# A change to a kernel

A Trainium2 kernel in Tile for eight cores. Each change is traced through the code before it is run; then its result is given, and at the end why.

## The inputs

From the reference program:

~~~python
kernel_name = 'mk_xattn_ffn_d1_seqx_r4_51124d'
~~~

The reference program's inputs, by name, type and shape, before any split over the cores:

~~~text
x: bfloat16 [2, 1024, 256]
ctx_1024: bfloat16 [2, 77, 256]
L0_xattn_Wq: bfloat16 [256, 256]
L0_xattn_Wkv: bfloat16 [32, 256]
L0_xattn_Wc: bfloat16 [256, 256]
L0_ffn_w1: bfloat16 [8, 1024, 256]
L0_ffn_w2: bfloat16 [8, 256, 512]
L0_ffn_router_w: bfloat16 [8, 256]
~~~

## The kernel

This version passes the check below. Lines that stand in the diff are not repeated here, as marked.

~~~python
# ... lines 1 to 5 stand in the diff
ACTF = mybir.ActivationFunctionType
AX = mybir.AxisListType
ENG = mybir.EngineType
NK = 77
C = 96
HB = [(0, 6), (6, 6), (12, 4)]
def input_shard_spec():
    return {
        "x": ("core_a", ("core_b", "hbm"), None),
        "ctx_1024": ("core_a", None, None),
        "L0_ffn_w1": (("core_a", "core_b", "hbm"), None, None),
        "L0_ffn_w2": (("core_a", "core_b", "hbm"), None, None),
    }
def kernel(tc, ins, outs):
    with (
        tc.sbuf_pool(name="sb", bufs=1) as sb,
        tc.psum_pool(name="ps", bufs=3) as ps,
        tc.psum_pool(name="ps2", bufs=4) as ps2,
        tc.psum_pool(name="ps1", bufs=1) as ps1,
        tc.manual_schedule(engines={ENG.PE, ENG.Activation, ENG.DVE, ENG.Pool, ENG.SP}),
    ):
        body(tc, ins, outs, sb, ps, ps2, ps1)
def body(tc, ins, outs, sb, ps, ps2, ps1):
    nc = tc.nc
    x, ctx = ins["x"], ins["ctx_1024"]
    Wq, Wkv, Wc = ins["L0_xattn_Wq"], ins["L0_xattn_Wkv"], ins["L0_xattn_Wc"]
    w1, w2, rw = ins["L0_ffn_w1"], ins["L0_ffn_w2"], ins["L0_ffn_router_w"]
    out = outs[0]
    groups = [list(range(8))]
    PE, ACT, DVE, POOL, SP = nc.tensor, nc.scalar, nc.vector, nc.gpsimd, nc.sync
    def pa(shape, dt=F32):
        return ps.tile(shape, dt, name="pa", tag="pa")
    def pb(shape, dt=F32):
# ... lines 39 to 48 stand in the diff
    SP.dma_start(out=wkv_sb[:], in_=Wkv[:, :])
    w1_sb = tl("w1_sb", [128, 2, 4, 256])
    SP.dma_start(out=w1_sb[:], in_=w1[0].rearrange("(g p n) d -> p g n d", g=2, p=128))
    w2_sb = tl("w2_sb", [128, 2, 512])
    SP.dma_start(out=w2_sb[:], in_=w2[0].rearrange("(k p) i -> p k i", p=128))
    wc_sb = tl("wc_sb", [128, 2, 256])
    SP.dma_start(out=wc_sb[:], in_=Wc[:, :].rearrange("(k p) d -> p k d", p=128))
    rw_sb = tl("rw_sb", [8, 256])
    SP.dma_start(out=rw_sb[:], in_=rw[:, :])
    ones_bf = tl("ones_bf", [128, 128])
    DVE.memset(ones_bf[:], 1.0)
    nones = tl("nones", [128, 1])
    DVE.memset(nones[:], -1.0)
    warm = tl("warm", [128, 1], F32)
    DVE.memset(warm[:], 0.0)
    ACT.activation(warm[:], warm[:], ACTF.Exp)
    nhalf = tl("nhalf", [128, 2], F32)
    DVE.memset(nhalf[:], -0.5)
    ident = tl("ident", [128, 128])
    POOL.affine_select(out=ident[:], in_=ones_bf[:], compare_op=ALU.is_equal, fill=0.0, base=0,
                       pattern=[[-1, 128]], channel_multiplier=1)
    hmask = tl("hmask", [96, 6, NK])
    POOL.affine_select(out=hmask[:], in_=ones_bf[:96, 0:1].unsqueeze(2).broadcast_to([96, 6, NK]),
# ... lines 72 to 111 stand in the diff
        xoT = tl("xoT", [128, 2, 256])
        t = pa([128, 2, 256], BF)
        for i in range(2):
# ... lines 115 to 173 stand in the diff
                               pattern=[[0, 17]], channel_multiplier=cm)
        utri = tl("utri", [128, 128])
        POOL.affine_select(out=utri[:], in_=ones_bf[:], compare_op=ALU.is_gt, fill=0.0, base=0,
                           pattern=[[1, 128]], channel_multiplier=-1)
# ... lines 178 to 308 stand in the diff
                for z in range(2):
                    PE.matmul(m[:, c], wc_sb[:, k, 128 * c:128 * c + 128], rwT[:, k, z],
                              start=k == 0 and z == 0, stop=k == 1 and z == 1)
# ... lines 312 to 317 stand in the diff
        srt = tl("srt", [128, 2, 8], F32)
        msk = tl("msk", [128, 2, 8])
        gs = tl("gs", [128, 2, 8], F32)
        ge = tl("ge", [128, 2, 8], F32)
        gsum = tl("gsum", [128, 2], F32)
        rgs = tl("rgs", [128, 2], F32)
        cw = tl("cw", [128, 2, 8])
        pos = tl("pos", [128, 2, 8])
        oh = tl("oh", [128, 2, 8, C])
        st2 = tl("st2", [128, 2, 6], F32)
        mv2 = tl("mv2", [128, 2, 2], F32)
        ve2 = tl("ve2", [128, 2], F32)
        rs2 = tl("rs2", [128, 2], F32)
        nb2 = tl("nb2", [128, 2], F32)
        def attn_pv(i):
            m = pb([128, 16, 17])
            first = True
            for z, n in ((0, 115), (1, 116)):
                for tr in range(5):
                    c = (4 * z + tr) if tr < 4 else 8 + z
                    if z == 0:
                        PE.matmul(m[:, 3 * tr:3 * tr + 2], pT[:n, i, c], vbd[:n, z], start=first, stop=False)
                        first = False
# ... lines 341 to 347 stand in the diff
            DVE.reciprocal(rd[:], m[:, :, 16:17])
            DVE.tensor_tensor(out=o_sb[:, i], in0=m[:, :, 0:16], in1=rd[:].broadcast_to([128, 16, 16]), op=ALU.mult)
        def attn_t(i):
            t = pb([128, 2, 128], BF)
            for k in range(2):
                PE.transpose(t[:, k, :], o_sb[:, i, 8 * k:8 * k + 8].rearrange("p a b -> p (a b)"), ident[:])
            ACT.copy(oT[:, :, 128 * i:128 * i + 128], t[:])
        def router_mm(i):
            tt = slice(128 * i, 128 * i + 128)
            g = pb([128, 8])
            for k in range(2):
                for z in range(2):
                    PE.matmul(g[:], xoT[:, k, tt], rwT[:, k, z], start=k == 0 and z == 0, stop=False)
            for k in range(2):
                for z in range(2):
# ... lines 363 to 371 stand in the diff
            DVE.tensor_scalar(out=gs[:, i], in0=g[:], scalar1=srt[:, i, 0:1], scalar2=None, op0=ALU.subtract)
        def pos_mm(i):
            p = pb([128, 8])
            if i:
                PE.matmul(p[:], ones_bf[:], msk[:, 0], start=True, stop=False)
# ... lines 377 to 391 stand in the diff
            DVE.tensor_tensor(
                out=oh[:, i, 4 * hf:4 * hf + 4], in0=iota[:, 4 * hf:4 * hf + 4],
                in1=pos[:, i, 4 * hf:4 * hf + 4].unsqueeze(2).broadcast_to([128, 4, C]), op=ALU.is_equal)
        def gates(i):
            ACT.activation(ge[:, i], gs[:, i], ACTF.Exp, scale=rs2[:, i:i + 1], accum_out=gsum[:, i:i + 1])
        def gates_n(i):
            DVE.reciprocal(rgs[:, i:i + 1], gsum[:, i:i + 1])
# ... lines 399 to 433 stand in the diff
        for j in range(4):
            s = pa([128, 2, 2 * C])
            for db in range(2):
# ... lines 437 to 443 stand in the diff
        def gate_up(u):
            q, j = units[u]
            s = pa([128, 2, 2, C])
            for gu in range(2):
                for e in range(2):
                    for k in range(2):
                        c0 = 256 * gu + 128 * k
                        PE.matmul(s[:, gu, e], wall[q][:, 2 * j + e, c0:c0 + 128], xs[:, j, k, C * e:C * e + C],
                                  start=k == 0, stop=k == 1)
            gl = tl("gl", [128, 2, C], bufs=3)
            ACT.activation(gl[:], s[:, 0], ACTF.Silu)
            yy = tl("yy", [128, 2, C], bufs=3)
            DVE.tensor_tensor(out=yy[:], in0=s[:, 1], in1=gl[:], op=ALU.mult)
            ybuf[u] = yy
        def down(u):
            q, j = units[u]
            for e in range(2):
                PE.matmul(yt[j][:, e], ybuf[u][:, e], wall[q][:, 2 * j + e, 512:768],
                          start=q == 0 and e == 0, stop=q == 3 and e == 1)
        cs = tl("cs", [C, 8], F32)
        cwT = tl("cwT", [C, 8, 256])
        def combine_weights():
            m = pa([C, 8])
            for e in range(8):
                for i in range(2):
                    PE.matmul(m[:, e:e + 1], oh[:, i, e], cw[:, i, e:e + 1], start=i == 0, stop=i == 1)
            DVE.tensor_copy(cs[:], m[:])
        def combine_matrix(j):
            t = pa([C, 2, 256], BF)
# ... lines 473 to 508 stand in the diff
~~~

## The check

Each version is built for the chip and then run in the instruction-level simulator with its race detector on. The run must end, and the outputs must be finite and agree with the reference within bounds. A version can fail by a data race, a semaphore race, a deadlock, NaN or inf, wrong values, a read of memory that it has not written, or a refusal by the build. The simulator fills memory that was never written with NaN and refuses most reads of bytes that still belong to an earlier tile. Tile gives a tile its slot at its first write; tiles of one tag take their slots in the order in which the code first writes them, while other ready work may be reordered; a deadlock over slots is found when the kernel is built.

## Change 1, to the kernel above

~~~diff
--- before.py
+++ after.py
@@ -1,5 +1,6 @@
 import concourse.bass as bass
 from concourse import mybir
+from concourse.libnrt import PhysicalAddress, get_dma_mask_from_physical, logical_to_physical_core_id
 BF = mybir.dt.bfloat16
 F32 = mybir.dt.float32
 ALU = mybir.AluOpType
@@ -39,10 +40,10 @@
         return ps2.tile(shape, dt, name="pb", tag="pb")
     def tl(name, shape, dt=BF, **kw):
         return sb.tile(shape, dt, name=name, **kw)
+    wq_sb = tl("wq_sb", [128, 2, 256])
+    SP.dma_start(out=wq_sb[:], in_=Wq[:, :].rearrange("(k p) d -> p k d", p=128))
     ctx_sb = tl("ctx_sb", [NK, 256])
-    SP.dma_start(out=ctx_sb[:], in_=ctx[0])
-    wq_sb = tl("wq_sb", [128, 2, 256])
-    ACT.dma_start(out=wq_sb[:], in_=Wq[:, :].rearrange("(k p) d -> p k d", p=128))
+    ACT.dma_start(out=ctx_sb[:], in_=ctx[0])
     xo_sb = tl("xo_sb", [128, 2, 256])
     SP.dma_start(out=xo_sb[:], in_=x[0].rearrange("(p n) d -> p n d", p=128))
     wkv_sb = tl("wkv_sb", [32, 256])
@@ -72,40 +73,42 @@
                        compare_op=ALU.is_ge, fill=0.0, base=0, pattern=[[-16, 6], [0, NK]], channel_multiplier=1)
     POOL.affine_select(out=hmask[:], in_=hmask[:], compare_op=ALU.is_ge, fill=0.0, base=15,
                        pattern=[[16, 6], [0, NK]], channel_multiplier=-1)
-    kbd = tl("kbd", [102, 6, NK])
-    POOL.affine_select(out=kbd[96:102], in_=nones[96:102].unsqueeze(2).broadcast_to([6, 6, NK]),
-                       compare_op=ALU.is_equal, fill=0.0, base=0, pattern=[[-1, 6], [0, NK]], channel_multiplier=1)
+    kbd = tl("kbd", [103, 6, NK])
+    POOL.affine_select(out=kbd[96:103], in_=nones[96:103].unsqueeze(2).broadcast_to([7, 6, NK]),
+                       compare_op=ALU.is_equal, fill=0.0, base=-1, pattern=[[-1, 6], [0, NK]], channel_multiplier=1)
     kbdf = kbd[:].rearrange("p a b -> p (a b)")
     pid = DVE.partition_id()
-    mst = tl("mst", [128, 2, 3, 102])
+    mst = tl("mst", [128, 2, 3, 104])
     DVE.memset(mst[:], 0.0)
-    qa = tl("qa", [102, 3, 256])
+    DVE.memset(mst[:, :, :, 96:97], 1.0)
+    qa = tl("qa", [103, 3, 256])
     DVE.memset(qa[64:96, 2], 0.0)
+    DVE.memset(qa[96:97, :, 128:256], 1.0)
     rep = tl("rep", [NK, 3, NK])
-    DVE.tensor_copy(rep[:], ident[:NK, :NK].unsqueeze(1).broadcast_to([NK, 3, NK]))
     repf = rep[:].rearrange("p a b -> p (a b)")
+    fill_ps = ps1.tile([128, 512], F32, name="fill", tag="px")
+    def fill(n, cols=512):
+        for _ in range(n):
+            PE.matmul(fill_ps[:, :cols], ones_bf[:], ones_bf[:].unsqueeze(1).broadcast_to([128, 4, 128])
+                      .rearrange("p a b -> p a b")[:, :cols // 128], start=True, stop=True)
     allr = tl("allr", [128, 8, 2, 256])
     wloc = tl("wloc", [NK, 1], F32)
     wall8 = tl("wall8", [NK, 8], F32)
     wp = [tl(f"wp{q}", [128, 6, 128]) for q in range(4)]
     wall = [tl(f"wall{q}", [128, 8, 768]) for q in range(4)]
     with tc.collective(replica_groups=groups, shared_outs=[w[:] for w in wall] + [allr[:], wall8[:]], sems=7) as cc:
+        fill(4)
         t = pa([128, 2, 128], BF)
         for k in range(2):
             PE.transpose(t[:, k, 0:NK], ctx_sb[:, 128 * k:128 * k + 128], ident[:NK, :NK])
         ctxT = tl("ctxT", [128, 2, NK])
-        DVE.tensor_copy(ctxT[:], t[:, :, 0:NK])
+        ACT.copy(ctxT[:], t[:, :, 0:NK])
+        fill(1, 256)
         wqj = tl("wqj", [128, 2, 256])
         wqm = tl("wqm", [128, 2], F32)
-        ACT.activation(wqj[:, 0], wq_sb[:, 0], ACTF.Copy, scale=-1.0 / 256, accum_out=wqm[:, 0:1])
-        DVE.tensor_scalar(out=wqj[:, 1], in0=wq_sb[:, 1], scalar1=-1.0 / 256, scalar2=None, op0=ALU.mult,
-                          op1=ALU.add, accum_out=wqm[:, 1:2])
-        t = pa([128, 2, 256], BF)
-        for db in range(2):
-            for k in range(2):
-                PE.transpose(t[:, db, 128 * k:128 * k + 128], wq_sb[:, k, 128 * db:128 * db + 128], ident[:])
-        wqT = tl("wqT", [128, 2, 256])
-        ACT.copy(wqT[:], t[:])
+        for k in range(2):
+            DVE.tensor_scalar(out=wqj[:, k], in0=wq_sb[:, k], scalar1=-1.0 / 256, scalar2=None, op0=ALU.mult,
+                              op1=ALU.add, accum_out=wqm[:, k:k + 1])
         wqc = tl("wqc", [128, 2, 256])
         for k in range(2):
             DVE.tensor_scalar(out=wqc[:, k], in0=wq_sb[:, k], scalar1=wqm[:, k:k + 1], scalar2=None, op0=ALU.add)
@@ -115,59 +118,62 @@
             for k in range(2):
                 PE.transpose(t[:, k, 128 * i:128 * i + 128], xo_sb[:, i, 128 * k:128 * k + 128], ident[:])
         ACT.copy(xoT[:], t[:])
-        m = pb([128, 2, NK])
-        for db in range(2):
-            for k in range(2):
-                PE.matmul(m[:, db, :], wqc[:, k, 128 * db:128 * db + 128], ctxT[:, k, :], start=k == 0, stop=k == 1)
-        kq = tl("kq", [128, 2, NK])
-        ACT.copy(kq[:], m[:])
         st1 = tl("st1", [128, 2, 6], F32)
         mv1 = tl("mv1", [128, 2, 2], F32)
         ve1 = tl("ve1", [128, 2], F32)
         rs1 = tl("rs1", [128, 2], F32)
-        for i in range(2):
-            DVE.bn_stats(out=st1[:, i], in_=xo_sb[:, i])
+        DVE.bn_stats(out=st1[:, 0], in_=xo_sb[:, 0])
+        m = pb([128, 2, NK])
+        for db in range(2):
+            for k in range(2):
+                PE.matmul(m[:, db, :], wqc[:, k, 128 * db:128 * db + 128], ctxT[:, k, :], start=k == 0, stop=k == 1)
+        kq = tl("kq", [128, 2, NK])
+        DVE.tensor_copy(kq[:], m[:])
+        fill(1, 256)
+        sc = pb([128, 2, NK])
+        for i in range(2):
+            for k in range(2):
+                PE.matmul(sc[:, i], xoT[:, k, 128 * i:128 * i + 128], kq[:, k, :], start=k == 0, stop=k == 1)
+        smx = tl("smx", [128, 2], F32)
+        eq = tl("eq", [128, 2, NK])
+        ties = tl("ties", [128, 2], F32)
+        rtb = tl("rtb", [128, 2])
+        DVE.bn_stats(out=st1[:, 1], in_=xo_sb[:, 1])
+        DVE.tensor_reduce(out=smx[:], in_=sc[:], axis=AX.X, op=ALU.max)
         for i in range(2):
             DVE.bn_aggr(out=mv1[:, i], in_=st1[:, i])
+        for i in range(2):
+            DVE.tensor_scalar(out=eq[:, i], in0=sc[:, i], scalar1=smx[:, i:i + 1], scalar2=None, op0=ALU.is_equal,
+                              op1=ALU.add, accum_out=ties[:, i:i + 1])
         DVE.tensor_scalar(out=ve1[:].unsqueeze(2), in0=mv1[:, :, 1:2], scalar1=1e-5, scalar2=None, op0=ALU.add)
         POOL.tensor_tensor(out=rs1[:], in0=ve1[:], in1=nhalf[:], op=ALU.pow)
+        with nc.allow_low_precision(reason="reciprocals of small counts"):
+            DVE.reciprocal(rtb[:], ties[:])
         t = pa([128, 2, 32], BF)
         for k in range(2):
             PE.transpose(t[:, k, :], wkv_sb[:, 128 * k:128 * k + 128], ident[:32, :32])
         wkvT = tl("wkvT", [128, 2, 32])
         wkrep = tl("wkrep", [128, 2, 6, 16])
         ACT.copy(wkrep[:], t[:, :, 0:16].unsqueeze(2).broadcast_to([128, 2, 6, 16]))
-        ACT.copy(wkvT[:], t[:])
-        sc = pb([128, 2, NK])
-        for i in range(2):
-            for k in range(2):
-                PE.matmul(sc[:, i], xoT[:, k, 128 * i:128 * i + 128], kq[:, k, :], start=k == 0, stop=k == 1)
-        smx = tl("smx", [128, 2], F32)
-        eq = tl("eq", [128, 2, NK])
-        ties = tl("ties", [128, 2], F32)
-        rtb = tl("rtb", [128, 2])
-        DVE.tensor_reduce(out=smx[:], in_=sc[:], axis=AX.X, op=ALU.max)
-        for i in range(2):
-            DVE.tensor_scalar(out=eq[:, i], in0=sc[:, i], scalar1=smx[:, i:i + 1], scalar2=None, op0=ALU.is_equal,
-                              op1=ALU.add, accum_out=ties[:, i:i + 1])
-        with nc.allow_low_precision(reason="reciprocals of small counts"):
-            DVE.reciprocal(rtb[:], ties[:])
+        t2 = pa([128, 2, 256], BF)
+        for db in range(2):
+            for k in range(2):
+                PE.transpose(t2[:, db, 128 * k:128 * k + 128], wq_sb[:, k, 128 * db:128 * db + 128], ident[:])
         mk = pb([96, NK])
         for k in range(2):
             PE.matmul(mk[:], wkrep[:, k].rearrange("p a b -> p (a b)"), ctxT[:, k, :], start=k == 0, stop=k == 1)
         ksb = tl("ksb", [96, NK])
+        wqT = tl("wqT", [128, 2, 256])
+        ACT.copy(wqT[:], t2[:])
         ACT.copy(ksb[:], mk[:])
-        POOL.tensor_tensor(out=kbd[0:96], in0=ksb[:].unsqueeze(1).broadcast_to([96, 6, NK]), in1=hmask[:], op=ALU.mult)
-        xn = tl("xn", [128, 2, 256])
-        for i in range(2):
-            DVE.tensor_scalar(out=xn[:, i], in0=xo_sb[:, i], scalar1=mv1[:, i, 0:1], scalar2=rs1[:, i:i + 1],
-                              op0=ALU.subtract, op1=ALU.mult)
+        ACT.copy(wkvT[:], t[:])
         mw = pb([NK, 1])
         for i in range(2):
             PE.matmul(mw[:], eq[:, i], rtb[:, i:i + 1], start=i == 0, stop=i == 1)
         ACT.copy(wloc[:], mw[:])
         cc.remote_dma_broadcast_einops(wall8[:], wloc[:], remote_sem=cc.sems[6], repeat="R p f -> S p (R f)")
         cc.wait_inc(cc.sems[6], 16, acquire=[wall8[:]])
+        POOL.tensor_tensor(out=kbd[0:96], in0=ksb[:].unsqueeze(1).broadcast_to([96, 6, NK]), in1=hmask[:], op=ALU.mult)
         hm2 = tl("hm2", [116, 2, 2, 17])
         for z, s, b0, cm in ((0, 0, 76, -1), (0, 1, -77, 1), (1, 0, 38, -1), (1, 1, -39, 1)):
             POOL.affine_select(out=hm2[:, z, s], in_=ones_bf[:116, 0:17], compare_op=ALU.is_ge, fill=0.0, base=b0,
@@ -178,131 +184,157 @@
         iota = tl("iota", [128, 8, C])
         POOL.iota(iota[:], pattern=[[0, 8], [1, C]], base=1, channel_multiplier=0,
                   allow_small_or_imprecise_dtypes=True)
-        t = pa([128, 2, 256], BF)
-        for i in range(2):
-            for k in range(2):
-                PE.transpose(t[:, k, 128 * i:128 * i + 128], xn[:, i, 128 * k:128 * k + 128], ident[:])
-        xnT = tl("xnT", [128, 2, 256])
-        DVE.tensor_copy(xnT[:], t[:])
         mv = pb([NK, 16])
         for k in range(2):
             PE.matmul(mv[:], ctxT[:, k, :], wkvT[:, k, 16:32], start=k == 0, stop=k == 1)
+        xn = tl("xn", [128, 2, 256])
+        xnT = tl("xnT", [128, 2, 256])
+        def normed(i):
+            DVE.tensor_scalar(out=xn[:, i], in0=xo_sb[:, i], scalar1=mv1[:, i, 0:1], scalar2=rs1[:, i:i + 1],
+                              op0=ALU.subtract, op1=ALU.mult)
+            t = pa([128, 2, 128], BF)
+            for k in range(2):
+                PE.transpose(t[:, k, :], xn[:, i, 128 * k:128 * k + 128], ident[:])
+            ACT.copy(xnT[:, :, 128 * i:128 * i + 128], t[:])
+        def queries(i):
+            tt = slice(128 * i, 128 * i + 128)
+            m = pa([96, 3, 128])
+            for b in range(3):
+                n = 96 if b < 2 else 64
+                for k in range(2):
+                    PE.matmul(m[:n, b], wqT[:, k, 96 * b:96 * b + n], xnT[:, k, tt], start=k == 0, stop=k == 1)
+            return m
+        def q_store(i, m):
+            tt = slice(128 * i, 128 * i + 128)
+            ACT.copy(qa[0:96, 0:2, tt], m[:, 0:2])
+            ACT.copy(qa[0:64, 2, tt], m[0:64, 2])
         w2v = w2_sb[:].rearrange("p k (i q) -> p k q i", q=4)
-        def weights(q):
+        def weights_t(q):
             t = pa([128, 6, 128], BF)
             for g in range(2):
                 for k in range(2):
                     PE.transpose(t[:, 2 * g + k, :], w1_sb[:, g, q, 128 * k:128 * k + 128], ident[:])
             for k in range(2):
                 PE.transpose(t[:, 4 + k, :], w2v[:, k, q, :], ident[:])
+            return t
+        def weights_s(q, t):
             ACT.copy(wp[q][:], t[:])
             cc.remote_dma_broadcast_einops(wall[q][:], wp[q][:].rearrange("p a b -> p (a b)"),
                                            remote_sem=cc.sems[q], repeat="R p f -> S p R f")
-        m0 = pa([96, 2, 256])
-        for b in range(2):
-            for k in range(2):
-                PE.matmul(m0[:, b], wqT[:, k, 96 * b:96 * b + 96], xnT[:, k, :], start=k == 0, stop=k == 1)
-        m1 = pa([64, 256])
-        for k in range(2):
-            PE.matmul(m1[:], wqT[:, k, 192:256], xnT[:, k, :], start=k == 0, stop=k == 1)
-        ACT.copy(qa[0:96, 0:2], m0[:])
+        fill(2)
+        normed(0)
+        normed(1)
+        fill(1, 256)
+        q0 = queries(0)
+        q_store(0, q0)
+        q1 = queries(1)
         wk = tl("wk", [NK, 1], F32)
         mkc = tl("mkc", [NK, 1], F32)
-        mk25 = tl("mk25", [NK, 1], F32)
         dmask = tl("dmask", [NK, NK])
-        v18 = tl("v18", [NK, 18])
+        v17 = tl("v17", [NK, 17])
+        vbd = tl("vbd", [116, 2, 2, 17])
         off = (pid // 4) * 4
+        DVE.tensor_copy(rep[:], ident[:NK, :NK].unsqueeze(1).broadcast_to([NK, 3, NK]))
         DVE.tensor_reduce(out=wk[:], in_=wall8[:, bass.ds(off, 4)], axis=AX.X, op=ALU.add)
         DVE.tensor_scalar(out=mkc[:], in0=wk[:], scalar1=0.0, scalar2=-1e30, op0=ALU.is_equal, op1=ALU.mult)
         DVE.tensor_scalar(out=dmask[:], in0=ident[:NK, :NK], scalar1=mkc[:], scalar2=None, op0=ALU.mult)
-        DVE.tensor_copy(qa[0:64, 2], m1[:])
         pT = tl("pT", [116, 2, 11, 128])
+        rm = {}
+        def rowmax_mm(i, b):
+            nh = HB[b][1]
+            m = pb([128, 6, NK])
+            rm[i, b] = m
+            mm = m[:, 0:nh].rearrange("p a b -> p (a b)")
+            if i:
+                PE.matmul(mm, qa[0:97, b, 128:256], kbdf[0:97, 0:NK * nh], start=True, stop=True)
+            else:
+                PE.matmul(mm, qa[0:96, b, 0:128], kbdf[0:96, 0:NK * nh], start=True, stop=False)
+        def rowmax_mask(b):
+            nh = HB[b][1]
+            PE.matmul(rm[0, b][:, 0:nh], ones_bf[:NK, :], dmask[:].unsqueeze(1).broadcast_to([NK, nh, NK]),
+                      start=False, stop=True)
         def rowmax(i, b):
-            h0, nh = HB[b]
-            m = pb([128, 6, NK])
-            mm = m[:, 0:nh].rearrange("p a b -> p (a b)")
-            PE.matmul(mm, qa[0:96, b, 128 * i:128 * i + 128], kbdf[0:96, 0:NK * nh], start=True, stop=False)
-            PE.matmul(m[:, 0:nh], ones_bf[:NK, :], dmask[:].unsqueeze(1).broadcast_to([NK, nh, NK]),
-                      start=False, stop=True)
-            DVE.tensor_reduce(out=mst[:, i, b, 96:96 + nh], in_=m[:, 0:nh], axis=AX.X, op=ALU.max)
+            nh = HB[b][1]
+            DVE.tensor_reduce(out=mst[:, i, b, 97:97 + nh], in_=rm[i, b][:, 0:nh], axis=AX.X, op=ALU.max)
         def rowmax_t(i):
-            t = pa([102, 3, 128], BF)
+            t = pa([103, 3, 128], BF)
             for b in range(3):
-                PE.transpose(t[:, b, :], mst[:, i, b], ident[:])
-            ACT.copy(qa[96:102, :, 128 * i:128 * i + 128], t[96:102])
+                PE.transpose(t[:, b, :], mst[:, i, b, 0:103], ident[:])
+            ACT.copy(qa[96:103, :, 128 * i:128 * i + 128], t[96:103])
         def chunk(s, i, b, col, n):
             PE.matmul(s[:n], kbdf[:, col:col + n], qa[:, b, 128 * i:128 * i + 128], start=True, stop=True)
-        def probs_a(i):
+        def probs(i, z):
             s = pa([128, 4, 128])
-            for tr in range(4):
-                chunk(s[:, tr], i, tr // 2, 231 * (tr % 2), 115)
-            ACT.activation(pT[:115, i, 0:4], s[:115], ACTF.Exp, scale=0.25, bias=bab[:115, 0:1])
-        def probs_b(i):
-            s = pa([128, 4, 128])
-            for tr in range(4):
-                chunk(s[:, tr], i, tr // 2, 231 * (tr % 2) + 115, 116)
-            ACT.activation(pT[:116, i, 4:8], s[:116], ACTF.Exp, scale=0.25, bias=bab[:116, 1:2])
-        def probs_c(i):
-            s = pa([128, 3, 128])
-            chunk(s[:, 0], i, 2, 0, 115)
-            chunk(s[:, 1], i, 2, 115, 116)
-            chunk(s[:, 2], i, 2, 231, 77)
-            ACT.activation(pT[:115, i, 8], s[:115, 0], ACTF.Exp, scale=0.25, bias=bab[:115, 0:1])
-            ACT.activation(pT[:116, i, 9], s[:116, 1], ACTF.Exp, scale=0.25, bias=bab[:116, 1:2])
-            ACT.activation(pT[:NK, i, 10], s[:NK, 2], ACTF.Exp, scale=0.25, bias=mk25[:])
+            if z < 2:
+                n = 115 + z
+                for tr in range(4):
+                    chunk(s[:, tr], i, tr // 2, 231 * (tr % 2) + 115 * z, n)
+                ACT.activation(pT[:n, i, 4 * z:4 * z + 4], s[:n], ACTF.Exp, scale=0.25)
+            else:
+                for c, (col, n) in enumerate(((0, 115), (115, 116), (231, 77))):
+                    chunk(s[:, c], i, 2, col, n)
+                ACT.activation(pT[:115, i, 8], s[:115, 0], ACTF.Exp, scale=0.25)
+                ACT.activation(pT[:116, i, 9], s[:116, 1], ACTF.Exp, scale=0.25)
+                ACT.activation(pT[:NK, i, 10], s[:NK, 2], ACTF.Exp, scale=0.25)
+        rowmax_mm(0, 0)
+        t = pb([128, NK])
+        PE.matmul(t[:], ones_bf[:NK, :], dmask[:], start=True, stop=True)
+        rowmax_mask(0)
+        ACT.copy(kbd[96:97], t[96:97].unsqueeze(1).broadcast_to([1, 6, NK]))
+        q_store(1, q1)
         rowmax(0, 0)
+        rowmax_mm(0, 1)
+        rowmax_mask(1)
         rowmax(0, 1)
+        rowmax_mm(0, 2)
+        rowmax_mask(2)
         rowmax(0, 2)
-        weights(0)
-        DVE.tensor_scalar(out=v18[:, 0:16], in0=mv[:], scalar1=wk[:], scalar2=None, op0=ALU.mult)
-        DVE.tensor_copy(v18[:, 16:17], wk[:])
-        DVE.tensor_scalar(out=mk25[:], in0=mkc[:], scalar1=0.25, scalar2=None, op0=ALU.mult)
-        DVE.tensor_copy(v18[:, 17:18], mk25[:])
-        vr = pa([128, 2, 18])
-        PE.matmul(vr[:115, 0], repf[:, 0:115], v18[:], start=True, stop=True)
-        PE.matmul(vr[:116, 1], repf[:, 115:231], v18[:], start=True, stop=True)
+        w0 = weights_t(0)
+        weights_s(0, w0)
+        rowmax_mm(1, 0)
         rowmax(1, 0)
-        bab = tl("bab", [116, 2], F32)
-        vbd = tl("vbd", [116, 2, 2, 17])
+        rowmax_t(0)
+        rowmax_mm(1, 1)
+        rowmax(1, 1)
+        rowmax_mm(1, 2)
+        rowmax(1, 2)
+        probs(0, 0)
+        w1t = weights_t(1)
+        DVE.tensor_scalar(out=v17[:, 0:16], in0=mv[:], scalar1=wk[:], scalar2=None, op0=ALU.mult)
+        DVE.tensor_copy(v17[:, 16:17], wk[:])
+        probs(0, 1)
+        weights_s(1, w1t)
+        rowmax_t(1)
+        probs(0, 2)
+        vr = pb([128, 2, 17])
+        PE.matmul(vr[:115, 0], repf[:, 0:115], v17[:], start=True, stop=True)
+        PE.matmul(vr[:116, 1], repf[:, 115:231], v17[:], start=True, stop=True)
         for z, n in ((0, 115), (1, 116)):
-            ACT.copy(bab[:n, z:z + 1], vr[:n, z, 17:18])
-        rowmax_t(0)
-        rowmax(1, 1)
-        rowmax(1, 2)
-        for z, n in ((0, 115), (1, 116)):
-            DVE.tensor_tensor(out=vbd[:n, z], in0=vr[:n, z, 0:17].unsqueeze(1).broadcast_to([n, 2, 17]),
+            DVE.tensor_tensor(out=vbd[:n, z], in0=vr[:n, z].unsqueeze(1).broadcast_to([n, 2, 17]),
                               in1=hm2[:n, z], op=ALU.mult)
-        weights(1)
-        probs_a(0)
-        probs_b(0)
-        rowmax_t(1)
-        probs_c(0)
-        probs_a(1)
-        probs_b(1)
-        probs_c(1)
-        px = ps1.tile([128, 2, 256], F32, name="px", tag="px")
-        x2 = tl("x2", [128, 2, 256], F32)
         rwm = tl("rwm", [8, 1], F32)
         rwj = tl("rwj", [8, 256])
         DVE.tensor_scalar(out=rwj[:], in0=rw_sb[:], scalar1=-1.0 / 256, scalar2=None, op0=ALU.mult, op1=ALU.add,
                           accum_out=rwm[:])
+        t = pa([128, 2, 256], BF)
+        for db in range(2):
+            for k in range(2):
+                PE.transpose(t[:, db, 128 * k:128 * k + 128], wc_sb[:, k, 128 * db:128 * db + 128], ident[:])
+        wcT = tl("wcT", [128, 2, 256])
+        DVE.tensor_copy(wcT[:], t[:])
         rwc = tl("rwc", [8, 256], F32)
         DVE.tensor_scalar(out=rwc[:], in0=rw_sb[:], scalar1=rwm[:], scalar2=None, op0=ALU.add)
         rwhl = tl("rwhl", [8, 2, 256])
         DVE.tensor_copy(rwhl[:, 0], rwc[:])
         DVE.tensor_tensor(out=rwhl[:, 1], in0=rwc[:], in1=rwhl[:, 0], op=ALU.subtract)
+        probs(1, 0)
         t = pb([128, 2, 2, 8], BF)
         for z in range(2):
             for k in range(2):
                 PE.transpose(t[:, k, z, :], rwhl[:, z, 128 * k:128 * k + 128], ident[:8, :8])
         rwT = tl("rwT", [128, 2, 2, 8])
         DVE.tensor_copy(rwT[:], t[:])
-        t = pb([128, 2, 256], BF)
-        for db in range(2):
-            for k in range(2):
-                PE.transpose(t[:, db, 128 * k:128 * k + 128], wc_sb[:, k, 128 * db:128 * db + 128], ident[:])
-        wcT = tl("wcT", [128, 2, 256])
-        DVE.tensor_copy(wcT[:], t[:])
+        probs(1, 1)
         m = pb([128, 2, 8])
         for c in range(2):
             for k in range(2):
@@ -312,6 +344,9 @@
         gw = tl("gw", [128, 2, 2, 8])
         DVE.tensor_copy(gw[:, :, 0], m[:])
         DVE.tensor_tensor(out=gw[:, :, 1], in0=m[:], in1=gw[:, :, 0], op=ALU.subtract)
+        probs(1, 2)
+        px = [None, None]
+        x2 = tl("x2", [128, 2, 256], F32)
         o_sb = tl("o_sb", [128, 2, 16, 16])
         oT = tl("oT", [128, 2, 256])
         xb = tl("xb", [128, 2, 256])
@@ -341,7 +376,7 @@
                     else:
                         for s in range(2):
                             PE.matmul(m[:, 3 * tr + 1 + s], pT[:n, i, c], vbd[:n, z, s], start=False, stop=False)
-            PE.matmul(m[:, 15], pT[:NK, i, 10], v18[:, 0:17], start=False, stop=True)
+            PE.matmul(m[:, 15], pT[:NK, i, 10], v17[:], start=False, stop=True)
             return m
         def attn_norm(i, m):
             rd = tl("rd", [128, 16, 1], F32, bufs=2)
@@ -363,9 +398,10 @@
                     PE.matmul(g[:], oT[:, k, tt], gw[:, k, z], start=False, stop=k == 1 and z == 1)
             return g
         def residual(i):
-            PE.matmul(px[:, i], ident[:], xo_sb[:, i], start=True, stop=False)
-            for k in range(2):
-                PE.matmul(px[:, i], oT[:, k, 128 * i:128 * i + 128], wcT[:, k, :], start=False, stop=k == 1)
+            px[i] = ps1.tile([128, 256], F32, name="px", tag="px") if i == 0 else pb([128, 256])
+            PE.matmul(px[i][:], ident[:], xo_sb[:, i], start=True, stop=False)
+            for k in range(2):
+                PE.matmul(px[i][:], oT[:, k, 128 * i:128 * i + 128], wcT[:, k, :], start=False, stop=k == 1)
         def top2(i, g):
             DVE.max(out=srt[:, i], in_=g[:])
             DVE.tensor_scalar(out=msk[:, i], in0=g[:], scalar1=srt[:, i, 1:2], scalar2=None, op0=ALU.is_ge)
@@ -377,15 +413,17 @@
             PE.matmul(p[:], utri[:], msk[:, i], start=i == 0, stop=True)
             return p
         def stats2(i):
-            DVE.bn_stats(out=st2[:, i], in_=px[:, i])
+            DVE.bn_stats(out=st2[:, i], in_=px[i][:])
             DVE.bn_aggr(out=mv2[:, i], in_=st2[:, i])
             DVE.tensor_scalar(out=ve2[:, i:i + 1], in0=mv2[:, i, 1:2], scalar1=1e-5, scalar2=None, op0=ALU.add)
             POOL.tensor_tensor(out=rs2[:, i:i + 1], in0=ve2[:, i:i + 1], in1=nhalf[:, 0:1], op=ALU.pow)
         def apply2(i):
             DVE.scalar_tensor_tensor(out=nb2[:, i:i + 1], in0=mv2[:, i, 0:1], scalar=-1.0, in1=rs2[:, i:i + 1],
                                      op0=ALU.mult, op1=ALU.mult)
-            ACT.activation(xb[:, i], px[:, i], ACTF.Identity, scale=rs2[:, i:i + 1], bias=nb2[:, i:i + 1])
-            ACT.copy(x2[:, i], px[:, i])
+            ACT.activation(xb[:, i], px[i][:], ACTF.Identity, scale=rs2[:, i:i + 1], bias=nb2[:, i:i + 1])
+        def apply2_dve(i):
+            DVE.tensor_scalar(out=xb[:, i], in0=px[i][:], scalar1=mv2[:, i, 0:1], scalar2=rs2[:, i:i + 1],
+                              op0=ALU.subtract, op1=ALU.mult)
         def positions(i, p):
             DVE.scalar_tensor_tensor(out=pos[:, i], in0=p[:], scalar=1.0, in1=msk[:, i], op0=ALU.add, op1=ALU.mult)
         def onehot(i, hf):
@@ -399,35 +437,37 @@
             DVE.tensor_scalar(out=cw[:, i], in0=ge[:, i], scalar1=rgs[:, i:i + 1], scalar2=None, op0=ALU.mult)
         m = attn_pv(0)
         attn_norm(0, m)
-        weights(2)
+        w2t = weights_t(2)
         attn_t(0)
+        weights_s(2, w2t)
         g0 = router_mm(0)
         residual(0)
         m = attn_pv(1)
         top2(0, g0)
+        p0 = pos_mm(0)
         stats2(0)
-        p0 = pos_mm(0)
+        attn_norm(1, m)
         positions(0, p0)
-        attn_norm(1, m)
-        weights(3)
+        w3t = weights_t(3)
         attn_t(1)
         g1 = router_mm(1)
         residual(1)
+        weights_s(3, w3t)
         onehot(0, 0)
-        onehot(0, 1)
+        top2(1, g1)
+        p1 = pos_mm(1)
+        stats2(1)
+        positions(1, p1)
         gates(0)
         apply2(0)
-        top2(1, g1)
-        stats2(1)
-        p1 = pos_mm(1)
-        positions(1, p1)
+        ACT.copy(x2[:, 0], px[0][:])
+        onehot(0, 1)
         onehot(1, 0)
         gates(1)
-        apply2(1)
+        ACT.copy(x2[:, 1], px[1][:])
+        ACT.activation(warm[:], warm[:], ACTF.Silu)
+        apply2_dve(1)
         onehot(1, 1)
-        ACT.activation(warm[:], warm[:], ACTF.Silu)
-        gates_n(0)
-        gates_n(1)
         for q in range(4):
             cc.wait_inc(cc.sems[q], 16, acquire=[wall[q][:]])
         xs = tl("xs", [128, 4, 2, 2 * C])
@@ -437,7 +477,9 @@
                 for i in range(2):
                     PE.matmul(s[:, db], xb[:, i, 128 * db:128 * db + 128],
                               oh[:, i, 2 * j:2 * j + 2].rearrange("p a b -> p (a b)"), start=i == 0, stop=i == 1)
-            (ACT.copy if j % 2 else DVE.tensor_copy)(xs[:, j], s[:])
+            (ACT.copy if j >= 2 else DVE.tensor_copy)(xs[:, j], s[:])
+        gates_n(0)
+        gates_n(1)
         yt = [pb([C, 2, 256]) for j in range(4)]
         units = [(q, j) for q in range(4) for j in range(4)]
         ybuf = {}
@@ -473,36 +515,54 @@
             for e in range(2):
                 for i in range(2):
                     PE.transpose(t[:, e, 128 * i:128 * i + 128], oh[:, i, 2 * j + e], ident[:])
-            for e in range(2):
-                DVE.tensor_scalar(out=cwT[:, 2 * j + e], in0=t[:, e], scalar1=cs[:, 2 * j + e:2 * j + e + 1],
-                                  scalar2=None, op0=ALU.mult)
+            DVE.tensor_scalar(out=cwT[:, 2 * j], in0=t[:, 0], scalar1=cs[:, 2 * j:2 * j + 1], scalar2=None,
+                              op0=ALU.mult)
+            ACT.activation(cwT[:, 2 * j + 1], t[:, 1], ACTF.Copy, scale=cs[:, 2 * j + 1:2 * j + 2])
         ysb = tl("ysb", [C, 8, 256])
-        f = None
-        LOOK = 2
-        for u in range(len(units)):
+        f = [None, None]
+        def ys_copy(j):
+            ACT.copy(ysb[:, 2 * j], yt[j][:, 0])
+            DVE.tensor_copy(ysb[:, 2 * j + 1], yt[j][:, 1])
+        def combine(j):
+            if j == 0:
+                f[0] = ps1.tile([128, 256], F32, name="f0", tag="px")
+                f[1] = pb([128, 256])
+            for i in range(2):
+                for e in (2 * j, 2 * j + 1):
+                    PE.matmul(f[i][:], cwT[:, e, 128 * i:128 * i + 128], ysb[:, e], start=e == 0, stop=e == 7)
+        for u in range(16):
             gate_up(u)
             if u == 3:
                 combine_weights()
             if 4 <= u < 8:
                 combine_matrix(u - 4)
-            if u >= LOOK:
-                down(u - LOOK)
-            if u - LOOK >= 12:
-                j = u - LOOK - 12
-                (ACT.copy if j % 2 else DVE.tensor_copy)(ysb[:, 2 * j:2 * j + 2], yt[j][:])
-        for u in range(len(units) - LOOK, len(units)):
-            down(u)
-            j = u - 12
-            (ACT.copy if j % 2 else DVE.tensor_copy)(ysb[:, 2 * j:2 * j + 2], yt[j][:])
-        res = tl("res", [128, 2, 256])
-        for i in range(2):
-            f = pa([128, 256])
-            for e in range(8):
-                PE.matmul(f[:], cwT[:, e, 128 * i:128 * i + 128], ysb[:, e], start=e == 0, stop=e == 7)
-            DVE.tensor_tensor(out=res[:, i], in0=f[:], in1=x2[:, i], op=ALU.add)
-            cc.remote_dma_broadcast_einops(allr[:, :, i], res[:, i], remote_sem=cc.sems[4 + i],
-                                           repeat="R p f -> S p R f")
+            if u >= 2:
+                down(u - 2)
+            if u >= 14:
+                ys_copy(u - 14)
+        down(14)
+        ys_copy(2)
+        combine(0)
+        down(15)
+        ys_copy(3)
+        for j in range(1, 4):
+            combine(j)
+        for i in range(2):
+            DVE.tensor_tensor(out=allr[:, 0, i], in0=f[i][:], in1=x2[:, i], op=ALU.add)
+        for arm in tc.SwitchCoreId([ENG.Pool], n=128):
+            base = arm.logical - arm.logical % 8
+            phys = [logical_to_physical_core_id(base + r) for r in range(8)]
+            mask = [get_dma_mask_from_physical(p, phys[0]) for p in phys]
+            r = arm.logical % 8
+            for i in range(2):
+                if r:
+                    cc.remote_dma(allr[:, r, i], allr[:, 0, i], remote_sem=cc.sems[4 + i],
+                                  pid=PhysicalAddress.from_phys(phys[0]).pnc, routing_id=arm.pa.rid,
+                                  dma_engine_mask=mask[r])
+            if r == 0:
+                for i in range(2):
+                    cc.wait_inc(cc.sems[4 + i], sum(bin(mask[z]).count("1") for z in range(1, 8)),
+                                acquire=[allr[:, 1:8, i]])
         ov = out[:].flatten_outer_dims().rearrange("(r p n) d -> p r n d", r=8, p=128)
         for i in range(2):
-            cc.wait_inc(cc.sems[4 + i], 16, acquire=[allr[:, :, i]])
             SP.dma_start(out=ov[:, :, i], in_=allr[:, :, i])
~~~

### Trace

1. The diff in order:
   - Import of the physical-core helpers.
   - `wq_sb` and `ctx_sb` swap queues.
   - `kbd`, `qa` and `mst` grow to carry a mask row at partition 96; `fill` adds dummy matmuls into a `px`-tag bank.
   - wq sums go to DVE; `kq`, `sc` and statistics are reordered; `kbd[0:96]` moves behind the `sems[6]` wait.
   - Normalisation and queries split per half; `rowmax` splits into matmul, mask and reduce; `probs` loses its biases; `v18` becomes `v17`; `vr` moves from `pa` to `pb`.
   - `px` becomes one ps1 tile and one `pb` tile; the last stages reorder.
   - `cwT` and `ysb` copies split between ACT and DVE; `combine` uses ps1 and `pb`.
   - The final broadcast on `sems[4]`, `sems[5]` becomes sends to rank 0.

2. Mask row. `affine_select` on `kbd[96:103]` uses `base=-1`, so local row p keeps -1 where p-1 equals the head: row 0 is all fill, rows 1 to 6 serve heads 0 to 5. Then `ACT.copy(kbd[96:97], t[96:97]...)` puts the mask there. Is `t` the mask? `ones_bf[:NK, :]` against `dmask` sums a diagonal, so each row is mkc per key. Partition 96 of `t` is written, since the output has 128 rows. Start 96 and counts 7 and 1 stay inside one quadrant.

3. `qa` row 96. For i=1 `rowmax_mm` reads `qa[0:97, b, 128:256]`; `DVE.memset(qa[96:97, :, 128:256], 1.0)` wrote it. For i=0 it reads only rows 0 to 95 and adds the mask by `rowmax_mask`. `mst` column 96 is 1.0 and columns 97 to 102 hold maxima or zero, so `rowmax_t` writes 1 and the maxima to rows 96 to 102. `chunk` multiplies 103 rows: score + mask - max. Rows 64 to 95 of the third block are zero by memset. Dropping the bias is therefore balanced by row 96, and masked keys give exp of about -2.5e29, zero.

4. Interleaved accumulation: `rowmax_mm(0, 0)` opens a group, `t` runs in another `pb` tile, then `rowmax_mask(0)` closes it. Does the start of `t` clear its bits? The Trainium skill (PSUM) states that a first matmul clears only the bank holding its output across the written quadrants. The two live tiles occupy different banks. Closed.

5. Slots of `pb`, four. `mv` is written before the row maxima and now read only by `v17` after `rowmax(1, 2)`. Sequence: mv, rm00, t, rm01 fill four; rm02 needs one. rm00 is released by `rowmax(0, 0)` on DVE, which precedes anything that waits for rm02, and `t` by the ACT copy. Slots come from a free pool, so `mv` need not be the one returned. rm10, rm11, rm12 reuse the other three. `vr` follows; v17 precedes it on DVE. No cycle.

6. Slots of `pa`, three. The wkv `t` stays live past `t2` until `ACT.copy(wkvT[:], t[:])`: two live. The normed tiles release by ACT copies; q0 releases at `q_store(0)`, q1 at `q_store(1)`. On ACT, `q_store(1)` waits behind the kbd copy, whose PE and DVE inputs do not need q1 stored. `w0` comes afterwards. Closed.

7. `px` tag, one buffer: fill_ps ends at the last `fill(1, 256)`, px[0] begins at `residual(0)`, f0 begins at `combine(0)`. px[0] readers are stats2, apply2 and the x2 copy, all long before. px[1] holds one `pb` slot beside g1, t1 and p1: four at most, and each releases. `yt` takes four after px[1]'s last read by `apply2_dve(1)`. f[1] is the fifth: yt[0] was read for the last time in `ys_copy(0)` at u=14, written before `combine(0)`. It gets that slot.

8. Last loop: u=14 runs down(12) and ys_copy(0); u=15 down(13) and ys_copy(1); then down(14), ys_copy(2), combine(0), down(15), ys_copy(3), combine(1..3). f[i] starts at e=0 and stops at e=7, in two banks. `down` completes q=3 for each j before its copy.

9. PSUM sharing of two readers: `ys_copy` has ACT and DVE in the bank of yt[j], `combine_matrix` in that of `t`, x2 and `apply2_dve` in that of px[1]. The Trainium skill states that two engines in one bank and quadrant collide, even on reads. Each pair is on one tile, and the framework serializes same-bank pairs of two engines within a tensor.

10. Moved Pool work: `kbd[0:96]` now stands after `cc.wait_inc(cc.sems[6], 16...)`. The send needs wloc, from mw, eq and rtb, none of which needs kbd. rs1 stays earlier on Pool. No cross-core cycle.

11. `fill` output is two-dimensional, [128,512] or [128,256], against a moving operand of [128,4,128] or [128,2,128]; element counts agree at 512 and 256, one bank at most. `ones_bf` is set by a memset before.

12. Final exchange. Each core writes only `allr[:, 0, i]` from `f[i]` and x2. For r=1 to 7, `cc.remote_dma(allr[:, r, i], allr[:, 0, i], ...)` goes to `phys[0]`, the group's rank 0. Rank 0 waits for the engine-mask counts of z=1 to 7 and acquires `allr[:, 1:8, i]`; all eight slots are then filled, its own in slot 0. Sends and counts use the same mask, so the target is consistent.

13. What do ranks 1 to 7 hold? On rank 3, `allr[:, 0]` has its own rows; nobody sends to rank 3, so slots 1 to 7 have no writer. The old broadcast filled all slots on all cores. Yet `SP.dma_start(out=ov[:, :, i], in_=allr[:, :, i])` stands outside the switch and outside `if r == 0`. Every core executes it and reads all eight slots. On seven cores seven of eight slots were never written, so they read as NaN, and slot 0 holds rows of another rank's place. No printed line initialises `allr`.

14. Weighing. Arithmetic, slots and banks close. The unwritten read on ranks 1 to 7 is certain on every schedule; it matters unless only rank 0's output is checked, which no printed line settles. The asymmetry looks deliberate, which leaves room for a pass. The forecast is a read of never-written memory at the last store, with considerable doubt.

Verdict before the run: it reads memory that it has not written, or goes out of bounds (chance of passing: 46 in 100).

### Result

The version read memory that it had not written, or went out of bounds.

~~~text
concourse.bass_interp.WorkerFailure: Worker process crashed during simulation: 2 (exit code 1), 3 (exit code 1), 4 (exit code 1), 6 (exit code 1), 7 (exit code 1), 8 (exit code 1)
Worker 2 raised RuntimeError: Attempt to read data for sbuf tensor allr_150 (id: 24) accessed memory that's partially uninitialized
(The other workers' errors are in this exception's `raised`, and on stderr.)
~~~

## Trying a fix

Step 13 found it. Worker 2's partially uninitialized `allr_150` is `allr`, read by the unconditional final store; six workers are listed. The store must run only where slots 1 to 7 arrive, so it belongs in the `r == 0` arm, issued from Pool, the engine that takes that switch.

~~~diff
--- before.py
+++ after.py
@@ -550,4 +550,5 @@
         for i in range(2):
             DVE.tensor_tensor(out=allr[:, 0, i], in0=f[i][:], in1=x2[:, i], op=ALU.add)
+        ov = out[:].flatten_outer_dims().rearrange("(r p n) d -> p r n d", r=8, p=128)
         for arm in tc.SwitchCoreId([ENG.Pool], n=128):
             base = arm.logical - arm.logical % 8
@@ -564,5 +565,3 @@
                     cc.wait_inc(cc.sems[4 + i], sum(bin(mask[z]).count("1") for z in range(1, 8)),
                                 acquire=[allr[:, 1:8, i]])
-        ov = out[:].flatten_outer_dims().rearrange("(r p n) d -> p r n d", r=8, p=128)
-        for i in range(2):
-            SP.dma_start(out=ov[:, :, i], in_=allr[:, :, i])
+                    POOL.dma_start(out=ov[:, :, i], in_=allr[:, :, i])
~~~

Rank 0 fills slot 0 itself and waits for seven senders before its store; the other ranks no longer read the empty slots. The new risk is that their `out` stays unwritten, which fails if the check compares every core, as no printed line settles. The gather to one rank suggests that it does not. The mask-based count has not been proved by a completed run and might hide a second fault. Chance of passing: 60 in 100.

The patched version passed the check.

The run passed. It confirms that the store on rank 0 alone meets the check and that the mask-based count completes in the simulator; the patched version was not run on a chip. The patch cures the unwritten read and keeps the gather to one rank. It gives up the store on SP, which Pool now issues, and leaves `out` unwritten on ranks 1 to 7. The printed code shows no other reader of slots 1 to 7.

## Why change 1 failed

The rule is that a core may store only what it has written or received; it comes from the stated check. A `cc.wait_inc` supplies no data: it declares a count that this core's later accesses of the acquired buffer wait for, and the one for this gather stands under `if r == 0`. Before the change `cc.remote_dma_broadcast_einops(allr[:, :, i], ...)` pushed every core's rows into every core's `allr`, so a store on all eight cores was safe.

On a chip nothing would stop: ranks 1 to 7 would store stale SBUF bytes to their own `out`. Harm follows if those outputs are used; the printed code does not say which cores' outputs count.

The trace in hindsight. The forecast was right. Step 13 decided it: the store "stands outside the switch and outside `if r == 0`", while step 12 had shown that only rank 0 receives. Step 13 counts seven such cores and the message lists six workers; nothing printed says why the seventh is not in the list.

One clause is false: step 14 says that the read "matters unless only rank 0's output is checked". The patched version stores on rank 0 alone and passes, while the failing version was refused for the read itself, whichever outputs are compared. For the same reason the run stopped at the read, before the NaN of step 13 could reach an output.

The patched version leaves the attention and combine hunks alone, so its pass supports the closings of steps 2 to 11 together, in the simulator only; no run tested them one by one. Step 5 left open which free slot is returned.

To carry over. When an all-to-all push is replaced by sends to one rank, check that every later read of the slots filled by those sends runs only on that rank, unless the other ranks fill those slots in some other way; a store left after the core switch still executes on all of them.
